# A change to a kernel

A Trainium2 kernel in raw Bass. Each change is traced through the code before it is run; then its result is given, and at the end why.

## The inputs

From the reference program:

~~~python
kernel_name = 'mk_macaron_d2_jaxref_r8_f95d7f'
~~~

The reference program's inputs, by name, type and shape:

~~~text
L0_attn_x: float32 [32, 256, 128]
L0_attn_Wq: float32 [128, 128]
L0_attn_bq: float32 [128]
L0_attn_Wd: float32 [128, 32]
L0_attn_bd: float32 [32]
L0_attn_Wu: float32 [32, 256]
L0_attn_bu: float32 [256]
L0_attn_Wo: float32 [128, 128]
L0_attn_bo: float32 [128]
L0_ffn_weight: float32 [128, 128]
L0_ffn_aux_weight1: float32 [128, 128]
L0_ffn_aux_weight2: float32 [128, 128]
L0_ffn_bias: float32 [128]
L1_attn_Q: float32 [64, 128, 16]
L1_attn_K: float32 [64, 128, 16]
L1_attn_V: float32 [64, 128, 16]
L1_attn_W: float32 [128, 64, 16]
L1_ffn_w_freq_real: float32 [128, 128]
L1_ffn_w_freq_imag: float32 [128, 128]
L1_ffn_bias: float32 [128]
~~~

## The kernel

This version passes the check below. Parts that the changes do not touch are left out, as marked.

~~~python
import concourse.bass as bass
import numpy as np
from concourse import mybir
from contextlib import ExitStack
F32 = mybir.dt.float32
F32R = mybir.dt.float32r
BF16 = mybir.dt.bfloat16
ALU = mybir.AluOpType
ACT = mybir.ActivationFunctionType
AX = mybir.AxisListType
B, T, D = 32, 256, 128
P = 128
TILES = B * T // P
BT = T // P
G = 16
GT = TILES // G
GB = B // G
GW = GT * D
H0, R = 16, 32
E0 = D // H0
H, DQ, DV = 16, 64, 64
PAIRS = H // 2
# ... lines 23 to 26 left out
OUT_SCALE = 1.0 / H
# ... lines 28 to 39 left out
def count(n):
    return n.i * n.step + n.base if isinstance(n, Count) else n
# ... lines 42 to 46 left out
    last = (G - LEAD) // 2
    before = []
# ... lines 49 to 61 left out
        before = stages
    for t in range(G - LEAD, G):
        turn(before, t)
def batches(eng, batch):
    batch(0, 0, first=True)
    batch(1, 1)
    with eng.bass.Fori(1, B // 2 - 1, engines=[eng.engine], head_slot={eng.engine: 0}) as i:
        for j in range(2):
            batch(Count(i, 2, j), j)
    batch(B - 2, 0)
    batch(B - 1, 1, last=True)
def has_batch(b):
    return isinstance(b, Count) or b < B
def above_0(n):
    return isinstance(n, Count) or n > 0
def build(nc, x, Wq, bq, Wd, bd, Wu, bu, Wo, bo, W1, W2, W3, ffn_bias, Q, K, V, W, w_re, w_im, fft_bias, dft, out):
    ctx = ExitStack()
    with ctx:
        def sb(name, shape, dt=F32):
            return ctx.enter_context(nc.sbuf_tensor(name, shape, dt))
        def sem(name):
            return ctx.enter_context(nc.semaphore(name))
        x_all = sb("x_all", [P, TILES * D])
        ident = sb("ident", [P, P])
        mask = sb("mask", [P, T])
        ones_bf = sb("ones_bf", [P, 512], BF16)
        head_mask = sb("head_mask", [P, GB, P])
        wq_s = sb("wq_s", [P, D]); wd_s = sb("wd_s", [P, R]); wu_s = sb("wu_s", [R, 2 * D])
        bd_s = sb("bd_s", [R, 1]); wo_s = sb("wo_s", [P, D])
        w123_s = sb("w123_s", [P, 3, D]); wre_s = sb("wre_s", [P, D]); wim_s = sb("wim_s", [P, D])
# ... lines 92 to 98 stand in the diff
        wt_s = sb("wt_s", [P, 3, D])
        w23 = sb("w23", [P, D]); wc = sb("wc", [P, D])
        wkv_hi = sb("wkv_hi", [P, 2 * D], F32R); wkv_lo = sb("wkv_lo", [P, 2 * D], F32R)
        wq_hi = sb("wq_hi", [P, D], F32R); wq_lo = sb("wq_lo", [P, D], F32R); bq_col = sb("bq_col", [P, 1])
        abT = sb("abT", [P, 2, D]); circ = sb("circ", [P, D])
        bias_bf = sb("bias_bf", [P, 5 * D], BF16)
        kvrow = sb("kvrow", [1, 2 * D])
# ... lines 106 to 112 stand in the diff
        neg_mean = sb("neg_mean", [P, 2, GT]); shift = sb("shift", [P, 2, GT])
        act_pause = sb("act_pause", [P, 2])
        pause = sb("pause", [P, 7])
        z_bst = sb("z_bst", [P, BT, 6]); z_mv = sb("z_mv", [P, BT, 2]); z_veps = sb("z_veps", [P, BT])
        z_rstd = sb("z_rstd", [P, BT]); z_xn = sb("z_xn", [P, BT * D]); z_xT = sb("z_xT", [P, T])
# ... lines 118 to 139 stand in the diff
        pool_const = sem("pool_const");
        su_pe = sem("su_pe"); su_ev = sem("su_ev"); su_row = sem("su_row"); bias_ready = sem("bias_ready")
        su_hi = sem("su_hi"); su_lo = sem("su_lo"); w_heads_ready = sem("w_heads_ready")
        stats_done = sem("stats_done"); mv_ready = sem("mv_ready")
        pool_step = sem("pool_step"); rstd_ready = sem("rstd_ready")
        shift_ready = sem("shift_ready"); neg_mean_ready = sem("neg_mean_ready")
        xn_ready = sem("xn_ready"); xn_act_ready = sem("xn_act_ready"); tr_done = sem("tr_done"); xT_ready = sem("xT_ready"); xllo_ready = sem("xllo_ready"); wlin_ready = sem("wlin_ready")
        mm_done = sem("mm_done"); th_ready = sem("th_ready"); x_ready = sem("x_ready")
        q_done = sem("q_done"); kv_done = sem("kv_done"); ek_ready = sem("ek_ready"); eq_ready = sem("eq_ready"); v0_ready = sem("v0_ready"); phk_ready = sem("phk_ready"); phq_ready = sem("phq_ready")
        ctx_done = sem("ctx_done"); cbd_ready = sem("cbd_ready"); nd_done = sem("nd_done")
        den_ready = sem("den_ready"); zr_ready = sem("zr_ready"); y0_ready = sem("y0_ready"); y0t_done = sem("y0t_done"); yT0_ready = sem("yT0_ready")
        qk_done = sem("qk_done"); qk_out = sem("qk_out"); qkhi_ready = sem("qkhi_ready"); qklo_ready = sem("qklo_ready")
# ... lines 152 to 158 stand in the diff
        z_rstd_ready = sem("z_rstd_ready"); z_xn_ready = sem("z_xn_ready"); z_tr_done = sem("z_tr_done")
        z_xT_ready = sem("z_xT_ready"); out_ready = sem("out_ready"); out_done = sem("out_done")
        block = ctx.enter_context(nc.Block())
        FFN_LOADS, SMALL_LOADS, BIAS_LOADS = 3, 9, 4
        X_LOADS = (0, 2, 5, G)
        def xg(g, t=0, n=GT):
            return x_all[:, bass.ds(count(g * GW + t * D), n * D)]
        def xb(b, t=0, n=BT):
            return x_all[:, bass.ds(count(b * (BT * D) + t * D), n * D)]
# ... lines 168 to 173 left out
        V_BANKS, W_BANKS = (4, 7), (0, 6)
        BANK_QK, BANK_S, BANK_X, BANK_T, BANK_Y = 0, 1, 5, 6, 7
        FIRST_V_BANKS = (BANK_X, BANK_T)
        FFN1, LIN, FFN2, SPEC1 = range(4)
        SOFT = 4 * G
        ACT_TILES = {FFN1: 2, LIN: 3, FFN2: 2, SPEC1: 2}
# ... lines 180 to 186 stand in the diff
            def tiles_of(a, b0, b1):
                return a[b0:b1].rearrange("b (t p) d -> p (b t) d", p=P)
            for k, w in enumerate((W1, W2, W3)):
                sp.dma_start(w123_s[:, k, :], w).then_inc(in_ffn, 16)
            for loaded, g0, g1 in zip(in_x, X_LOADS, X_LOADS[1:]):
# ... lines 192 to 195 left out
                sp.dma_start(x_all[:, g0 * GW:g1 * GW].rearrange("p (t d) -> p t d", d=D), tiles_of(x, g0 * GB, g1 * GB)).then_inc(loaded, 16)
# ... lines 197 to 207 left out
        def _(pool):
            nc.gpsimd.memset(ident[:], 0.0).then_inc(pool_step, 1)
# ... lines 210 to 219 left out
            nc.gpsimd.affine_select(out=mask[:], in_=mask[:], compare_op=ALU.is_ge, fill=MASKED, base=P,
                                    pattern=[[-1, T]], channel_multiplier=1).then_inc(pool_const, 1)
# ... lines 222 to 228 left out
            def inv_std(n, j, w):
# ... lines 230 to 234 left out
                if w == GT:
                    nc.gpsimd.tensor_tensor(neg_mean[:, j, :], mv[:, j, :, 0], minus_1[:], ALU.mult).then_inc(neg_mean_ready, 1)
# ... lines 237 to 239 left out
                if w == GT:
                    pool.wait_ge(rstd_ready, count(n + 1))
                    pool.wait_ge(neg_mean_ready, count(n + 1))
                    nc.gpsimd.tensor_tensor(shift[:, j, :], neg_mean[:, j, :], rstd[:, j, :], ALU.mult).then_inc(shift_ready, 1)
            def g_inv_std(phase):
                return lambda g, j: inv_std(g + phase * G, j, GT)
            phases(pool, [[(5, g_inv_std(phase))] for phase in (FFN1, LIN, FFN2, SPEC1)])
            def scale_probs(n, j, buf):
                pool.wait_ge(rinv_ready, count(n + 1))
                r = rinv[:, j, :].rearrange("p (h q) -> p h q", h=2)
                nc.gpsimd.tensor_tensor(pr[:, buf, :, 0, :], pr[:, buf, :, 0, :],
                                        r[:, :, 0:1].to_broadcast([P, 2, P]), ALU.mult)
                nc.gpsimd.tensor_tensor(pr[:, buf, :, 1:3, :].rearrange("p h b k -> p h (b k)"),
                                        pr[:, buf, :, 1:3, :].rearrange("p h b k -> p h (b k)"),
                                        r[:, :, 1:2].to_broadcast([P, 2, 2 * P]), ALU.mult).then_inc(pn_ready, 1)
            pool.wait_ge(in_vw, 32)
            nc.gpsimd.tensor_copy(w_heads.rearrange("d (h v) -> d h v", h=H),
                                  w_raw.rearrange("d (v h) -> d h v", h=H)).then_inc(w_heads_ready, 1)
            def z_inv_std(b):
                pool.wait_ge(z_mv_ready, count(b + 1))
                if above_0(b):
                    pool.wait_ge(z_xn_ready, count(BT * b))
                nc.gpsimd.tensor_tensor(z_veps[:], z_mv[:, :, 1], eps_t[:, 0:BT], ALU.add).then_inc(z_veps_ready, 1)
                pool.wait_ge(z_veps_ready, count(b + 1))
# ... lines 264 to 277 stand in the diff
            nc.vector.memset(bias_bf[:], 0.0)
            nc.vector.memset(kvrow[:], 0.0)
            steps = [0]
            def rowstep(ins):
                steps[0] += 1
                ins.then_inc(su_row, 1)
                dve.wait_ge(su_row, count(steps[0]))
            def split(cur, at, n):
                for part in range(3):
                    piece = bias_bf[32 * part:32 * part + 1, at:at + n]
                    rowstep(nc.vector.tensor_copy(piece, cur))
                    if part < 2:
                        nxt = rest[:, part, 0:n]
                        rowstep(nc.vector.tensor_copy(nxt, piece))
                        rowstep(nc.vector.tensor_tensor(nxt, cur, nxt, ALU.subtract))
                        cur = nxt
            def bias_parts():
                dve.wait_ge(in_bias, 16 * BIAS_LOADS)
                rowstep(nc.vector.tensor_scalar(rows[:, FFT_B:FFT_B + D], rows[:, FFT_B:FFT_B + D], 0.5, None, ALU.mult))
                split(rows[:, 0:3 * D], 0, 3 * D)
                nc.vector.memset(kvrow[:, 0:1], 0.0).then_inc(bias_ready, 1)
            def bias_of_keys_values():
                dve.wait_ge(su_ev, 5)
                nc.vector.tensor_tensor(wkv_lo[:], ps[:, 4, 0:2 * D], wkv_hi[:].bitcast(F32), ALU.subtract)
                nc.vector.tensor_tensor(wq_lo[:], wq_s[:], wq_hi[:].bitcast(F32), ALU.subtract).then_inc(wlin_ready, 1)
# ... lines 303 to 330 left out
            def g_stats(phase):
                def f(g, j):
                    if phase == FFN1 and isinstance(g, int) and g in X_LOADS:
                        dve.wait_ge(in_x[X_LOADS.index(g)], 16)
# ... lines 335 to 338 left out
            def add_tanh(k):
                def f(g, j):
                    dve.wait_ge(th_ready, count(g + (k * G + 1)))
                    nc.vector.scalar_tensor_tensor(out=xg(g), in0=th[:, j, :], scalar=0.5, in1=xg(g),
                                                   op0=ALU.mult, op1=ALU.add).then_inc(x_ready, 1)
# ... lines 344 to 361 left out
            def x_lin_low(g, j):
# ... lines 363 to 366 left out
                nc.vector.tensor_tensor(xl_lo[:, j, :], ps[:, 0, :], xl_hi[:, j, :].bitcast(F32), ALU.subtract).then_inc(xllo_ready, 1)
            def context_mask(g, j):
# ... lines 369 to 373 left out
                nc.vector.tensor_tensor(cbd[:, :, P:], head_mask[:].rearrange("p b (h e) -> p b h e", e=E0)[:, :, :, 0],
                                        c[:, :, P:P + 1].to_broadcast([P, GB, H0]), ALU.mult).then_inc(cbd_ready, 1)
            def z_and_y(g, j):
# ... lines 377 to 383 left out
                nc.vector.tensor_tensor(y0[:].rearrange("p t (h e) -> p t h e", e=E0),
                                        num_den[:, :, 0:P].rearrange("p t (h e) -> p t h e", e=E0),
                                        zr[:].unsqueeze(3).to_broadcast([P, GT, H0, E0]), ALU.mult).then_inc(y0_ready, 1)
# ... lines 387 to 396 left out
            def x_low(b, j):
# ... lines 398 to 400 left out
                nc.vector.tensor_tensor(x_lo[:, j, :], ps[:, BANK_X, 0:T], x_hi[:, j, :].bitcast(F32), ALU.subtract).then_inc(xlo_ready, 1)
            def qk_low(n, j):
# ... lines 403 to 405 left out
                nc.vector.tensor_tensor(qk_lo[:, j], qk_raw[:, P:] if j == 0 else ps[:, BANK_QK, P:],
                                        qk_hi[:, j].bitcast(F32), ALU.subtract).then_inc(qklo_ready, 1)
# ... lines 408 to 424 left out
            def probs_T(n, j):
                dve.wait_ge(pt_done, count(n + 1))
                if above_0(n - 1):
                    dve.wait_ge(pv_done, count(n - 1))
                nc.vector.tensor_copy(pT[:, j].rearrange("p h b q -> p (h b q)")[:, 0:512],
                                      ps[:, BANK_T, :]).then_inc(pTa_ready, 1)
            def values_copy(b, j, c):
                dve.wait_ge(v_done, count(4 * b + (c + 1)))
                if c == 0:
                    if above_0(PAIRS * (b - 1)):
                        dve.wait_ge(pv_done, count(PAIRS * (b - 1)))
                nc.vector.tensor_copy(vv[:, j, c % 2, 512 * (c // 2):512 * (c // 2) + 512], ps[:, BANK_X, :]).then_inc(v_ready, 1)
            def add_z(b, w_after=None):
                dve.wait_ge(w_done, count(b + 1 if w_after is None else w_after))
                nc.vector.tensor_tensor(xb(b), ps[:, BANK_X, 0:BT * D], xb(b), ALU.add).then_inc(x_ready, 1)
            def add_spectral(b, w_after):
                dve.wait_ge(w_done, count(w_after))
                nc.vector.tensor_tensor(xb(b), ps[:, BANK_X, BT * D:], xb(b), ALU.add).then_inc(out_ready, 1)
            def z_stats(b):
                dve.wait_ge(x_ready, count(b + (SOFT + 1)))
                nc.vector.memset(pause[:, 6:7], 0.0)
                for t in range(BT):
# ... lines 447 to 450 left out
                for t in range(BT):
                    last = nc.vector.bn_aggr(z_mv[:, t, :], z_bst[:, t, :])
                last.then_inc(z_mv_ready, 1)
            def z_norm(b, t):
# ... lines 455 to 458 left out
                nc.vector.tensor_scalar(z_xn[:, t * D:(t + 1) * D], xb(b, t, 1), z_mv[:, t, 0:1],
                                        z_rstd[:, t:t + 1], ALU.subtract, ALU.mult).then_inc(z_xn_ready, 1)
            def qk_weights_low():
                for i in range(4):
                    dve.wait_ge(su_hi, count(i + 1))
                    at = slice(512 * (i % 2), 512 * (i % 2) + 512)
                    nc.vector.scalar_tensor_tensor(out=wqk_lo[:, i // 2, at], in0=ps[:, i, :], scalar=QK_SCALES[i // 2],
                                                   in1=wqk_hi[:, i // 2, at].bitcast(F32),
                                                   op0=ALU.mult, op1=ALU.subtract).then_inc(su_lo, 1)
            def v_low():
                for i in range(2):
# ... lines 470 to 481 stand in the diff
            mask_scores(0, 0)
            mask_scores(1, 1)
            def batch(b, jb, first=False, last=False):
                for p in range(0, PAIRS, 2):
# ... lines 486 to 489 left out
                    if p == LN_TURN and has_batch(b + 2):
                        ln_soft_stats(b + 2, jb)
                    if p == Z_TURN and not first:
                        z_stats(b - 1)
                    if p == X_TURN and not last:
                        x_low(b + 1, 1 - jb)
                    if p == 0:
                        values_copy(b, jb, 2)
                    if p == V_TURN and not last:
                        values_copy(b + 1, 1 - jb, 0)
                    if not (first and p == 0):
                        probs_T(n - 1, 1)
# ... lines 502 to 504 left out
                        z_norm(b - 2, 1)
                    if p + 1 == LN_TURN + 3 and has_batch(b + 2):
# ... lines 507 to 517 stand in the diff
                        mask_scores(n + 3, 1)
            batches(dve, batch)
            z_norm(B - 2, 0)
            z_norm(B - 2, 1)
            probs_T(B * PAIRS - 1, 1)
            add_spectral(B - 2, B)
            add_z(B - 1, B + 1)
            z_stats(B - 1)
            z_norm(B - 1, 0)
            z_norm(B - 1, 1)
            add_spectral(B - 1, B + 2)
        @block.scalar
        def _(act):
# ... lines 531 to 535 left out
            nc.scalar.copy(wt_s[:, 0:2, :].rearrange("p a d -> p (a d)"), ps[:, 0, 0:2 * D]).then_inc(su_ev, 1)
            act.wait_ge(su_pe, 2)
            nc.scalar.copy(w23[:], ps[:, 2, 0:D]).then_inc(su_ev, 1)
            act.wait_ge(su_pe, 3)
            nc.scalar.copy(wc[:], ps[:, 3, 0:D]).then_inc(su_ev, 1)
            def small_out():
                act.wait_ge(su_pe, 4)
                nc.scalar.copy(wt_s[0:R, 2, :], ps[0:R, 2, 0:D])
                nc.scalar.copy(abT[:, 0, :], ps[:, 3, 0:D])
                nc.scalar.mul(abT[:, 1, :], ps[:, 3, D:2 * D], -1.0).then_inc(su_ev, 1)
                act.wait_ge(su_pe, 5)
                nc.scalar.copy(wkv_hi[:], ps[:, 4, 0:2 * D])
                nc.scalar.copy(wq_hi[:], wq_s[:])
                nc.scalar.mul(circ[:], ps[:, 2, D:2 * D], 0.5 / D).then_inc(su_ev, 1)
            def qk_weights_high():
                for i in range(4):
                    act.wait_ge(su_pe, count(6 + i))
                    nc.scalar.mul(wqk_hi[:, i // 2, 512 * (i % 2):512 * (i % 2) + 512], ps[:, i, :], QK_SCALES[i // 2]).then_inc(su_hi, 1)
            def v_high():
                for i in range(2):
                    act.wait_ge(su_pe, count(10 + i))
                    nc.scalar.copy(v_hi[:, 512 * i:512 * i + 512], ps[:, V_BANKS[i], :]).then_inc(su_hi, 1)
# ... lines 558 to 564 stand in the diff
                    act.wait_ge(shift_ready, count(n + 1))
                    if above_0(n - 1):
                        act.wait_ge(tr_done, count(n - 1))
                    nc.scalar.copy(act_pause[:, j:j + 1], shift[:, j, 0:1])
                    for t in range(GT - ACT_TILES[phase], GT):
# ... lines 570 to 573 left out
            def xT_out(phase):
                def f(g, j):
# ... lines 576 to 582 left out
                    if phase == LIN:
                        nc.scalar.copy(xl_hi[:, j, :], ps[:, 0, :]).then_inc(xT_ready, 1)
                    else:
                        nc.scalar.copy(xT[:, j, :], ps[:, j, :]).then_inc(xT_ready, 1)
# ... lines 587 to 594 left out
            def exp_k(g, j):
# ... lines 596 to 598 left out
                nc.scalar.activation(ek[:], kv[:, :, 0:P], ACT.Exp, bias=-1.0).then_inc(ek_ready, 1)
            def values_lin(g, j):
                if above_0(g):
                    act.wait_ge(ctx_done, count(g))
                nc.scalar.copy(vones[:, :, 0:P], kv[:, :, P:2 * P]).then_inc(v0_ready, 1)
            def exp_q(g, j):
# ... lines 605 to 608 left out
                nc.scalar.activation(rq[:], ps[:, LIN_Q, :], ACT.Relu, bias=bq_col[:]).then_inc(eq_ready, 1)
            def y0T_out(g, j):
                act.wait_ge(y0t_done, count(g + 1))
                act.wait_ge(mm_done, count(g + G))
                nc.scalar.copy(yT0[:], ps[:, y_turned(g), :]).then_inc(yT0_ready, 1)
# ... lines 614 to 618 left out
            def x_high(b, j):
# ... lines 620 to 622 left out
                nc.scalar.copy(x_hi[:, j, :], ps[:, BANK_X, 0:T]).then_inc(xhi_ready, 1)
            def qk_whole(n):
                act.wait_ge(qk_done, count(n + 1))
                if above_0(n - 1):
                    act.wait_ge(qklo_ready, count(n - 1))
                    act.wait_ge(s_done, count(2 * n - 2))
                nc.scalar.copy(qk_raw[:], ps[:, BANK_QK, :]).then_inc(qk_out, 1)
            def qk_high_even(n, evens):
# ... lines 631 to 633 left out
                nc.scalar.copy(qk_hi[:, 0], qk_raw[:, P:]).then_inc(qkhi_ready, 1)
            def qk_high_odd(n):
# ... lines 636 to 638 left out
                nc.scalar.copy(qk_odd[:], ps[:, BANK_QK, :].rearrange("p (s k) -> p s k", s=2)[:, :, 0:P])
                nc.scalar.copy(qk_hi[:, 1], ps[:, BANK_QK, P:]).then_inc(qkhi_ready, 1)
            def exp_head(n, j, h, buf):
# ... lines 642 to 648 left out
                for qt in range(2):
                    w = (qt + 1) * P
                    at = 2 * h + qt
                    dst = pr[:, buf, h, 0, :] if qt == 0 else pr[:, buf, h, 1:3, :].rearrange("p b k -> p (b k)")
                    last = nc.scalar.activation(dst, ps[:, BANK_S + 2 * j + h, qt * P:qt * P + w], ACT.Exp,
                                                bias=neg_max[:, j, at:at + 1], scale=-1.0, accum_out=rsum[:, j, at:at + 1])
                last.then_inc(exp_ready, 1)
            def probs_T(n, j):
                act.wait_ge(pt_done, count(n + 1))
                if above_0(n - 1):
                    act.wait_ge(pv_done, count(n - 1))
                nc.scalar.copy(pT[:, j].rearrange("p h b q -> p (h b q)")[:, 512:768], ps[:, BANK_Y, j * T:(j + 1) * T]).then_inc(pTb_ready, 1)
            def values_out(b, j, c, bank=BANK_X):
                act.wait_ge(v_done, count(4 * b + (c + 1)))
                if c == 0:
# ... lines 664 to 683 stand in the diff
                    act.wait_ge(w_done, count(b + 1 if w_after is None else w_after))
                nc.scalar.copy(z_xT[:], ps[:, BANK_X, T:2 * T]).then_inc(z_xT_ready, 1)
            qk_weights_high()
# ... lines 687 to 689 left out
            qk_whole(0)
# ... lines 691 to 694 left out
            exp_head(0, 0, 0, 0)
            exp_head(0, 0, 1, 0)
            def batch(b, jb, first=False, last=False):
# ... lines 698 to 710 stand in the diff
                        qk_high_even(n + 2, b * (PAIRS // 2) + (p // 2 + 2))
                    exp_head(n + 1, 1, 0, pr_of(p + 1))
                    if not (first and p == 0):
# ... lines 714 to 733 stand in the diff
            mm, tr = nc.tensor.matmul, nc.tensor.transpose
            wu_kv = wu_s[:].rearrange("r (h s e) -> r s h e", s=2, e=E0)
            pe.wait_ge(pool_const, 3)
            pe.wait_ge(in_ffn, 16 * FFN_LOADS)
            tr(ps[:, 0, 0:D], w123_s[:, 0, :], ident[:])
            tr(ps[:, 0, D:2 * D], w123_s[:, 1, :], ident[:]).then_inc(su_pe, 1)
            pe.wait_ge(su_ev, 1)
            mm(ps[:, 2, 0:D], wt_s[:, 1, :], w123_s[:, 2, :], start=True, stop=True).then_inc(su_pe, 1)
            pe.wait_ge(su_ev, 2)
            mm(ps[:, 3, 0:D], wt_s[:, 0, :], w23[:], start=True, stop=True).then_inc(su_pe, 1)
            pe.wait_ge(su_ev, 3)
            def small_products():
                pe.wait_ge(in_small, 16 * SMALL_LOADS)
                tr(ps[0:R, 2, 0:D], wd_s[:], ident[:])
                cos, sin, nsin = (dft_s[:, k, :] for k in range(3))
                mm(ps[:, 3, 0:D], wre_s[:], cos, start=True, stop=False, skip_group_check=True)
                mm(ps[:, 3, 0:D], wim_s[:], sin, start=False, stop=True, skip_group_check=True)
                mm(ps[:, 3, D:2 * D], wim_s[:], cos, start=True, stop=False, skip_group_check=True)
                mm(ps[:, 3, D:2 * D], wre_s[:], nsin, start=False, stop=True, skip_group_check=True).then_inc(su_pe, 1)
                pe.wait_ge(su_ev, 4)
                for s in range(2):
                    mm(ps[:, 4, s * D:(s + 1) * D], wt_s[0:R, 2, :], wu_kv[:, s], start=True, stop=True)
                for s in range(2):
                    mm(ps[0:1, 7, s * D:(s + 1) * D], bd_s[:], wu_kv[:, s], start=True, stop=True)
                mm(ps[:, 2, D:2 * D], abT[:, 0, :], cos, start=True, stop=False, skip_group_check=True)
                mm(ps[:, 2, D:2 * D], abT[:, 1, :], sin, start=False, stop=True, skip_group_check=True).then_inc(su_pe, 1)
# ... lines 760 to 773 left out
            def out_weights():
                pe.wait_ge(w_heads_ready, 1)
                pe.wait_ge(su_lo, 1)
# ... lines 777 to 805 left out
            def product(phase, w, bias, freed, before):
                def f(g, j):
# ... lines 808 to 815 left out
                    mm(bank.rearrange("p (t d) -> p t d", d=D), ones_bf[:, 0:P], bias_rows(bias, D), start=True, stop=False,
                       skip_group_check=True)
                    for t in range(GT):
                        last = mm(bank[:, t * D:(t + 1) * D], xT[:, j, t * P:(t + 1) * P], w, start=False, stop=True,
                                  skip_group_check=True)
                    last.then_inc(mm_done, 1)
                return f
            def keys_values(g, j):
# ... lines 824 to 827 left out
                if isinstance(g, int) and g == 0:
                    pe.wait_ge(su_ev, 5)
                    pe.wait_ge(wlin_ready, 1)
                    pe.wait_ge(bias_ready, 2)
                for k in range(2):
                    bank = ps[:, LIN_KV + k, :]
                    mm(bank.rearrange("p (t d) -> p t d", d=2 * D), ones_bf[:, 0:P], bias_rows(KV_B, 2 * D), start=True, stop=False,
                       skip_group_check=True)
                    for t in range(2):
                        at, o = slice((2 * k + t) * P, (2 * k + t + 1) * P), bank[:, t * 2 * D:(t + 1) * 2 * D]
# ... lines 838 to 841 left out
            def queries(g, j):
# ... lines 843 to 847 left out
                mm(o, wq_lo[:], xl_hi[:, j, :], start=False, stop=True, skip_group_check=True).then_inc(q_done, 1)
# ... lines 849 to 877 left out
            def lin_project_out(g, j):
                pe.wait_ge(yT0_ready, count(g + 1))
                pe.wait_ge(x_ready, count(g + G))
                mm(ps[:, LIN_O, :].rearrange("p (t d) -> p t d", d=D), ones_bf[:, 0:P], bias_rows(BO_B, D), start=True, stop=False,
                   skip_group_check=True)
                for t in range(GT):
                    last = mm(ps[:, LIN_O, t * D:(t + 1) * D], yT0[:, t * P:(t + 1) * P], wo_s[:], start=False, stop=True,
                              skip_group_check=True)
# ... lines 886 to 892 left out
            def x_transpose(b, j):
                pe.wait_ge(xn_ready, count(b + (SOFT + 1)))
                for t in range(BT):
                    last = tr(ps[:, BANK_X, t * P:(t + 1) * P], xn[:, j, t * D:(t + 1) * D], ident[:])
                last.then_inc(tr_done, 1)
            def qk_product(n, p, jb, j):
                of_pair = slice(p * 2 * DQ, (p + 1) * 2 * DQ)
# ... lines 900 to 905 left out
            def scores(n, jb, j):
# ... lines 907 to 913 left out
                for k, (q, key) in enumerate(((qk_hi, qk_hi), (qk_hi, qk_lo), (qk_lo, qk_hi))):
                    for h in range(2):
                        of_head = slice(h * DQ, (h + 1) * DQ)
                        last = mm(ps[:, BANK_S + 2 * j + h, P:P + T], q[of_head, j, 0:P], key[of_head, j, P:],
                                  start=(k == 0), stop=(k == 2), skip_group_check=True)
                        if k == 2:
                            last.then_inc(s_done, 1)
            def probs_transpose(n, j, buf, y_calls):
# ... lines 922 to 924 left out
                for k in range(6):
                    if k == 4 and above_0(n):
                        pe.wait_ge(pTb_ready, count(n))
                        pe.wait_ge(y_ready, count(y_calls))
                    to = ps[:, BANK_T, k * P:(k + 1) * P] if k < 4 else ps[:, BANK_Y, j * T + (k - 4) * P:j * T + (k - 3) * P]
                    last = tr(to, pr[:, buf, k // 3, k % 3, :], ident[:])
                last.then_inc(pt_done, 1)
            def values(b, j, c, bank=BANK_X):
                at = slice(512 * (c // 2), 512 * (c // 2) + 512)
                tok = slice((c % 2) * P, (c % 2 + 1) * P)
                mm(ps[:, bank, :], x_hi[:, j, tok], v_hi[:, at], start=True, stop=False, skip_group_check=True)
                mm(ps[:, bank, :], x_hi[:, j, tok], v_lo[:, at], start=False, stop=False, skip_group_check=True)
                mm(ps[:, bank, :], x_lo[:, j, tok], v_hi[:, at], start=False, stop=True, skip_group_check=True).then_inc(v_done, 1)
            def products(n, p, jb, j, half):
                pe.wait_ge(pTa_ready, count(n + 1))
                pe.wait_ge(pTb_ready, count(n + 1))
                for kt in range(BT):
                    for k in range(2):
                        h = 2 * p + k
                        last = mm(ps[k * DV:(k + 1) * DV, BANK_Y, half * T + kt * P:(half + 1) * T], vv[:, jb, kt, h * DV:(h + 1) * DV],
# ... lines 945 to 957 stand in the diff
                for t in range(BT):
                    last = tr(ps[:, BANK_X, T + t * P:T + (t + 1) * P], z_xn[:, t * D:(t + 1) * D], ident[:])
                last.then_inc(z_tr_done, 1)
            def spectral_product(b):
                o = ps[:, BANK_X, BT * D:]
                mm(o.rearrange("p (t d) -> p t d", d=D), ones_bf[:, 0:P],
                   bias_bf[:, FFT_B:FFT_B + D].unsqueeze(1).to_broadcast([P, BT, D]), start=True, stop=False, skip_group_check=True)
                for t in range(BT):
                    last = mm(o[:, t * D:(t + 1) * D], z_xT[:, t * P:(t + 1) * P], circ[:], start=False, stop=True,
                              skip_group_check=True)
                last.then_inc(w_done, 1)
            qk_weights()
            pe.wait_ge(x_ready, 4 * G)
            x_transpose(0, 0)
            v_weights()
# ... lines 973 to 983 stand in the diff
            scores(0, 0, 0)
            scores(1, 0, 1)
# ... lines 986 to 997 stand in the diff
                        else:
                            pe.wait_ge(qk_out, count(b * (PAIRS // 2) + (p // 2 + 2)))
                        qk_product(n + 2, (p + 2) % PAIRS, jb if p + 2 < PAIRS else 1 - jb, j)
# ... lines 1001 to 1015 stand in the diff
                            pe.wait_ge(x_ready, count(b + SOFT))
                        if above_0(b - 1):
                            pe.wait_ge(out_ready, count(b - 1))
                    if p > V_TURN and not last:
                        pe.wait_ge(v_ready, count(4 * (b + 1) + (p - V_TURN)))
                    if p >= V_TURN and not last:
# ... lines 1022 to 1027 stand in the diff
                            scores(n + 2, jb if p + 2 < PAIRS else 1 - jb, 1)
                        pe.wait_ge(pTb_ready, count(n))
                        if p > 1:
                            products(n - 2, p - 2, jb, 1, 0)
                        elif not first:
                            products(n - 2, PAIRS - 1, 1 - jb, 1, 0)
                        products(n - 1, p - 1, jb, 0, 1)
            batches(pe, batch)
            pe.wait_ge(out_ready, B - 2)
            spectral_transpose(B - 2)
            probs_transpose(B * PAIRS - 1, 1, pr_of(PAIRS - 1), B * PAIRS // 2)
            pe.wait_ge(z_xT_ready, B - 1)
# ... lines 1040 to 1046 stand in the diff
_INS = ["L0_attn_x", "L0_attn_Wq", "L0_attn_bq", "L0_attn_Wd", "L0_attn_bd", "L0_attn_Wu", "L0_attn_bu",
        "L0_attn_Wo", "L0_attn_bo", "L0_ffn_weight", "L0_ffn_aux_weight1", "L0_ffn_aux_weight2", "L0_ffn_bias",
        "L1_attn_Q", "L1_attn_K", "L1_attn_V", "L1_attn_W", "L1_ffn_w_freq_real", "L1_ffn_w_freq_imag", "L1_ffn_bias"]
# ... lines 1050 to 1052 left out
def kernel(**inputs):
# ... lines 1054 to 1063 left out
    args.append(nc.dram_tensor("out", (B, T, D), F32, kind="ExternalOutput").ap())
# ... lines 1065 to 1067 left out
~~~

## The check

Each version is built for the chip and then run in the instruction-level simulator with its race detector on. The run must end, and the outputs must be finite and agree with the reference within bounds. A version can fail by a data race, a semaphore race, a deadlock, NaN or inf, wrong values, a read of memory that it has not written, or a refusal by the build. The simulator fills memory that was never written with NaN and refuses most reads of bytes that still belong to an earlier tile.

## Change 1, to the kernel above

~~~diff
--- before.py
+++ after.py
@@ -92,7 +92,7 @@
         dft_s = sb("dft_s", [P, 3, D])
         rows = sb("rows", [1, 5 * D])
         FFN_B, FFT_B, BO_B, KV_B = 0, D, 2 * D, 3 * D
-        space = sb("space", [P, 2 * BT * H * DV + 2 * PAIRS * T])
+        space = sb("space", [P, 3 * D * H + 2 * DV * H])
         q_raw, k_raw, v_raw = (space[0:DQ, k * D * H:(k + 1) * D * H] for k in range(3))
         w_raw = space[:, 3 * D * H:3 * D * H + DV * H]
         w_heads = space[:, 3 * D * H + DV * H:3 * D * H + 2 * DV * H]
@@ -106,7 +106,9 @@
         rest = sb("rest", [1, 2, 3 * D])
         wqk_hi = sb("wqk_hi", [P, 2, H * DQ], F32R); wqk_lo = sb("wqk_lo", [P, 2, H * DQ], F32R)
         v_hi = sb("v_hi", [P, H * DV], F32R); v_lo = sb("v_lo", [P, H * DV], F32R)
-        wz = sb("wz", [P, PAIRS, D])
+        wz_hi = sb("wz_hi", [P, PAIRS, D], F32R);
+        y_hi = sb("y_hi", [P, 2 * PAIRS * T], F32R); y_lo = sb("y_lo", [P, 2 * PAIRS * T], F32R)
+        oT = sb("oT", [P, T])
         half_neg = sb("half_neg", [P, GT]); eps_t = sb("eps_t", [P, GT])
         bst = sb("bst", [P, 2, GT, 6]); mv = sb("mv", [P, 2, GT, 2])
         veps = sb("veps", [P, 2, GT]); rstd = sb("rstd", [P, 2, GT]); minus_1 = sb("minus_1", [P, GT])
@@ -118,22 +120,25 @@
         xn = sb("xn", [P, 2, GW])
         xT = sb("xT", [P, 2, GW])
         th = sb("th", [P, 2, GW])
-        xl_hi = sb("xl_hi", [P, 2, GW], F32R); xl_lo = sb("xl_lo", [P, 2, GW], F32R)
-        eq = sb("eq", [P, GW]); rq = sb("rq", [P, GW]); ek = sb("ek", [P, GT, P])
-        phq = sb("phq", [P, 2, GW]); phk = sb("phk", [P, GT, P])
+        xl_hi = y_hi[:, 0:2 * GW].rearrange("p (i n) -> p i n", i=2)
+        xl_lo = sb("xl_lo", [P, 2, GW], F32R)
+        pr = sb("pr", [P, 3, 2, 3, P])
+        eq = pr[:, 0].rearrange("p e k q -> p (e k q)")[:, 0:GW]; rq = pr[:, 1].rearrange("p e k q -> p (e k q)")[:, 0:GW]
+        phk = pr[:, 2].rearrange("p e k q -> p (e k) q")[:, 0:GT, :]
+        phq = sb("phq", [P, 2, GW])
+        pT = sb("pT", [P, 2, 2, 3, P])
+        ek, y0, yT0 = (pT.rearrange("p i e k q -> p (i e k) q")[:, GT * i:GT * (i + 1), :] for i in range(3))
+        yT0 = yT0.rearrange("p t n -> p (t n)")
         vones = sb("vones", [P, GT, P + 1])
         cbd = sb("cbd", [P, GB, P + H0])
         den = sb("den", [P, GT, H0]); zr = sb("zr", [P, GT, H0])
-        y0 = sb("y0", [P, GT, P]); yT0 = sb("yT0", [P, GW])
+        wz_lo = xl_lo.rearrange("p i (h d) -> p (i h) d", d=D)
+        y_raw = phq
         x_hi = sb("x_hi", [P, 2, T], F32R); x_lo = sb("x_lo", [P, 2, T], F32R)
         qk_raw = sb("qk_raw", [P, 2 * T]); qk_odd = sb("qk_odd", [P, 2, P])
         qk_hi = sb("qk_hi", [P, 2, P + T], F32R); qk_lo = sb("qk_lo", [P, 2, P + T], F32R)
         neg_max = sb("neg_max", [P, 2, 4]); rsum = sb("rsum", [P, 2, 4]); rinv = sb("rinv", [P, 2, 4])
-        pr = sb("pr", [P, 3, 2, 3, P])
-        pT = sb("pT", [P, 2, 2, 3, P])
         vv = space[:, 0:2 * BT * H * DV].rearrange("p (r t n) -> p r t n", r=2, t=BT)
-        y_ring = space[:, 2 * BT * H * DV:]
-        yT = y_ring.rearrange("p (r a t) -> p r a t", r=2, a=PAIRS)
         ps = ctx.enter_context(nc.psum_tensor("ps", [P, 8, 512], F32))
         in_x = [sem(f"in_x{k}") for k in range(3)]; in_ffn = sem("in_ffn")
         in_small = sem("in_small"); in_bias = sem("in_bias"); in_qk = sem("in_qk"); in_vw = sem("in_vw")
@@ -152,7 +157,7 @@
         s_done = sem("s_done"); max_ready = sem("max_ready"); exp_ready = sem("exp_ready")
         rinv_ready = sem("rinv_ready"); pn_ready = sem("pn_ready"); pt_done = sem("pt_done")
         pTa_ready = sem("pTa_ready"); pTb_ready = sem("pTb_ready")
-        pv_done = sem("pv_done"); y_ready = sem("y_ready")
+        pv_done = sem("pv_done"); y_ready = sem("y_ready"); yhi_ready = sem("yhi_ready"); ylo_ready = sem("ylo_ready"); o_done = sem("o_done"); o_ready = sem("o_ready")
         v_done = sem("v_done"); v_ready = sem("v_ready"); w_done = sem("w_done")
         xhi_ready = sem("xhi_ready"); xlo_ready = sem("xlo_ready")
         z_stats_done = sem("z_stats_done"); z_mv_ready = sem("z_mv_ready"); z_veps_ready = sem("z_veps_ready")
@@ -180,7 +185,12 @@
         X_TURN, LN_TURN, W_TURN, V_TURN, Z_TURN = 2, 4, 3, 6, 6
         def pr_of(p):
             return 0 if p % 2 == 0 else 1 + p % PAIRS // 2 % 2
-        W_STEPS = ((0, 6), (6, 12), (12, 16))
+        W_PAIRS = ((0, 3), (3, 6), (6, 8))
+        def y_places(jb, p):
+            at = jb * PAIRS + p - 1
+            if at > 0:
+                return [(slice((at - 1) * T, (at + 1) * T), slice(0, 2 * T))]
+            return [(slice((2 * PAIRS - 1) * T, 2 * PAIRS * T), slice(0, T)), (slice(0, T), slice(T, 2 * T))]
         QK_SCALES = (SCORE_SCALE, 1.0)
         @block.sync
         def _(sp):
@@ -264,14 +274,32 @@
                 nc.gpsimd.tensor_tensor(z_rstd[:], z_veps[:], half_neg[:, 0:BT], ALU.pow).then_inc(z_rstd_ready, 1)
             inv_std(SOFT, 0, BT)
             inv_std(SOFT + 1, 1, BT)
+            def y_low(b, jb, p, calls):
+                pool.wait_ge(yhi_ready, count(calls))
+                if p == 1 and above_0(b - 1):
+                    pool.wait_ge(o_done, count(b - 1))
+                for to, at in y_places(jb, p):
+                    last = nc.gpsimd.tensor_tensor(y_lo[:, to], y_raw[:, (p + 1) // 2 % 2, at], y_hi[:, to].bitcast(F32), ALU.subtract)
+                last.then_inc(ylo_ready, 1)
             def batch(b, jb, first=False, last=False):
                 for p in range(PAIRS):
                     scale_probs(b * PAIRS + p, p % 2, pr_of(p))
+                    if p == 0 and not first:
+                        y_low(b - 1, 1 - jb, PAIRS - 3, b * (PAIRS // 2) - 1)
+                    if p == 2 and not first:
+                        y_low(b - 1, 1 - jb, PAIRS - 1, b * (PAIRS // 2))
+                    if p == 4 or p == 6:
+                        y_low(b, jb, p - 3, b * (PAIRS // 2) + (p // 2 - 1))
                     if p == LN_TURN and has_batch(b + 2):
                         inv_std(b + (SOFT + 2), jb, BT)
                     if p == Z_TURN and not first:
                         z_inv_std(b - 1)
             batches(pool, batch)
+            y_low(B - 1, 1, PAIRS - 3, B * (PAIRS // 2) - 1)
+            y_low(B - 1, 1, PAIRS - 1, B * (PAIRS // 2))
+            pool.wait_ge(yhi_ready, B * (PAIRS // 2) + 1)
+            nc.gpsimd.tensor_tensor(y_lo[:, (2 * PAIRS - 1) * T:], y_raw[:, 1, 0:T], y_hi[:, (2 * PAIRS - 1) * T:].bitcast(F32),
+                                    ALU.subtract).then_inc(ylo_ready, 1)
             z_inv_std(B - 1)
         @block.vector
         def _(dve):
@@ -470,12 +498,19 @@
                     dve.wait_ge(su_hi, count(4 + i + 1))
                     nc.vector.tensor_tensor(v_lo[:, 512 * i:512 * i + 512], ps[:, V_BANKS[i], :],
                                             v_hi[:, 512 * i:512 * i + 512].bitcast(F32), ALU.subtract).then_inc(su_lo, 1)
+            def w_low():
+                for i in range(2):
+                    dve.wait_ge(su_hi, count(6 + i + 1))
+                    nc.vector.scalar_tensor_tensor(out=wz_lo[:, 4 * i:4 * i + 4, :].rearrange("p h d -> p (h d)"), in0=ps[:, W_BANKS[i], :],
+                                                   scalar=OUT_SCALE, in1=wz_hi[:, 4 * i:4 * i + 4, :].rearrange("p h d -> p (h d)").bitcast(F32),
+                                                   op0=ALU.mult, op1=ALU.subtract).then_inc(su_lo, 1)
             ln_soft_stats(0, 0)
             ln_soft_norm(0, 0)
             ln_soft_stats(1, 1)
             qk_weights_low()
             x_low(0, 0)
             v_low()
+            w_low()
             ln_soft_norm(1, 1)
             qk_low(0, 0)
             qk_low(1, 1)
@@ -507,11 +542,11 @@
                         ln_soft_norm(b + 2, jb)
                     if not (last and p == PAIRS - 2):
                         qk_low(n + 3, 1)
+                    probs_T(n, 0)
                     if p + 1 == W_TURN + 2 and not first:
                         add_z(b - 1)
                         if above_0(b - 1):
                             add_spectral(b - 2, b)
-                    probs_T(n, 0)
                     inv_sum(n + 1, 1)
                     if not (last and p == PAIRS - 2):
                         mask_scores(n + 2, 0)
@@ -558,7 +593,7 @@
             def w_out():
                 for i in range(2):
                     act.wait_ge(su_pe, count(12 + i))
-                    nc.scalar.mul(wz[:, 4 * i:4 * i + 4, :].rearrange("p h d -> p (h d)"), ps[:, W_BANKS[i], :], OUT_SCALE).then_inc(su_ev, 1)
+                    nc.scalar.mul(wz_hi[:, 4 * i:4 * i + 4, :].rearrange("p h d -> p (h d)"), ps[:, W_BANKS[i], :], OUT_SCALE).then_inc(su_hi, 1)
             def act_norm(phase):
                 def f(g, j):
                     n = g + phase * G
@@ -664,20 +699,29 @@
                     if above_0(PAIRS * (b - 1)):
                         act.wait_ge(pv_done, count(PAIRS * (b - 1)))
                 nc.scalar.copy(vv[:, j, c % 2, 512 * (c // 2):512 * (c // 2) + 512], ps[:, bank, :]).then_inc(v_ready, 1)
-            def y_out(b, jb, p, first=False):
+            def y_out(b, p, calls):
                 act.wait_ge(pv_done, count(b * PAIRS + p))
+                if above_0(calls - 2):
+                    act.wait_ge(ylo_ready, count(calls - 2))
+                nc.scalar.copy(y_raw[:, (p + 1) // 2 % 2, :], ps[:, BANK_Y, :]).then_inc(y_ready, 1)
+            def y_high(b, jb, p, first=False):
                 if p == 1 and above_0(b - 1):
-                    act.wait_ge(w_done, count(b - 1))
-                at = jb * PAIRS + p - 1
-                if at > 0:
-                    nc.scalar.copy(y_ring[:, (at - 1) * T:(at + 1) * T], ps[:, BANK_Y, :]).then_inc(y_ready, 1)
-                else:
-                    if not first:
-                        nc.scalar.copy(yT[:, 1, PAIRS - 1, :], ps[:, BANK_Y, 0:T])
-                    nc.scalar.copy(yT[:, 0, 0, :], ps[:, BANK_Y, T:2 * T]).then_inc(y_ready, 1)
+                    act.wait_ge(o_done, count(b - 1))
+                places = y_places(jb, p)
+                if first and p == 1:
+                    places = places[1:]
+                    nc.scalar.copy(y_hi[:, (2 * PAIRS - 1) * T:], y_raw[:, 1, 0:T])
+                for to, at in places:
+                    last = nc.scalar.copy(y_hi[:, to], y_raw[:, (p + 1) // 2 % 2, at])
+                last.then_inc(yhi_ready, 1)
             def last_y_out():
                 act.wait_ge(pv_done, B * PAIRS)
-                nc.scalar.copy(yT[:, 1, PAIRS - 1, :], ps[:, BANK_Y, 0:T]).then_inc(y_ready, 1)
+                act.wait_ge(ylo_ready, B * (PAIRS // 2) - 1)
+                nc.scalar.copy(y_raw[:, 1, 0:T], ps[:, BANK_Y, 0:T]).then_inc(y_ready, 1)
+                nc.scalar.copy(y_hi[:, (2 * PAIRS - 1) * T:], y_raw[:, 1, 0:T]).then_inc(yhi_ready, 1)
+            def o_out(b):
+                act.wait_ge(o_done, count(b + 1))
+                nc.scalar.copy(oT[:], ps[:, BANK_X, 0:T]).then_inc(o_ready, 1)
             def z_xT_out(b, w_after=None):
                 act.wait_ge(z_tr_done, count(b + 1))
                 if above_0(b):
@@ -698,13 +742,13 @@
                 for p in range(0, PAIRS, 2):
                     n = b * PAIRS + p
                     if p > 0:
-                        y_out(b, jb, p - 1, first)
+                        y_out(b, p - 1, b * (PAIRS // 2) + p // 2)
                     elif not first:
-                        y_out(b - 1, 1 - jb, PAIRS - 1)
+                        y_out(b - 1, PAIRS - 1, b * (PAIRS // 2))
+                    if not (last and p == PAIRS - 2):
+                        qk_whole(n + 2)
                     if p == X_TURN and not last:
                         x_high(b + 1, 1 - jb)
-                    if not (last and p == PAIRS - 2):
-                        qk_whole(n + 2)
                     if p == X_TURN and above_0(b - 1):
                         z_xT_out(b - 2)
                     if not (last and p == PAIRS - 2):
@@ -714,20 +758,28 @@
                         probs_T(n - 1, 1)
                     if not (last and p == PAIRS - 2):
                         qk_high_odd(n + 3)
+                    if p + 1 == W_TURN + 2 and not first:
+                        o_out(b - 1)
                     exp_head(n + 1, 1, 1, pr_of(p + 1))
                     if p == 0:
                         values_out(b, jb, 3)
                     if p == V_TURN and not last:
                         values_out(b + 1, 1 - jb, 1)
                     probs_T(n, 0)
+                    if p > 0:
+                        y_high(b, jb, p - 1, first)
+                    elif not first:
+                        y_high(b - 1, 1 - jb, PAIRS - 1)
                     if not (last and p == PAIRS - 2):
                         exp_head(n + 2, 0, 0, 0)
                         exp_head(n + 2, 0, 1, 0)
             batches(act, batch)
-            y_out(B - 1, 1, PAIRS - 1)
+            y_out(B - 1, PAIRS - 1, B * (PAIRS // 2))
+            y_high(B - 1, 1, PAIRS - 1)
             z_xT_out(B - 2)
             probs_T(B * PAIRS - 1, 1)
             last_y_out()
+            o_out(B - 1)
             z_xT_out(B - 1, B + 1)
         @block.tensor
         def _(pe):
@@ -945,13 +997,22 @@
                                   pT[:, j, k, 0:2, :] if kt == 0 else pT[:, j, k, 2, :], start=(kt == 0), stop=(kt == 1),
                                   skip_group_check=True)
                 last.then_inc(pv_done, 1)
-            def project_out(b, j, steps, only=False):
-                pe.wait_ge(y_ready, count(PAIRS // 2 * (b + 1) + 1))
-                for k in range(*steps):
-                    t, p = k // PAIRS, k % PAIRS
-                    last = mm(ps[:, BANK_X, t * D:(t + 1) * D], yT[:, j, p, t * P:(t + 1) * P], wz[:, p, :],
-                              start=(p == 0), stop=(p == PAIRS - 1), skip_group_check=True)
-                if (only or not above_0(b)) and steps[1] == BT * PAIRS:
+            def project_out(b, j, pairs):
+                calls = PAIRS // 2 * (b + 1)
+                for p in range(*pairs):
+                    if p in (0, 3, 5, 7):
+                        pe.wait_ge(ylo_ready, count(calls + (-2, -1, 0, 1)[(0, 3, 5, 7).index(p)]))
+                    of_pair = slice((j * PAIRS + p) * T, (j * PAIRS + p + 1) * T)
+                    mm(ps[:, BANK_X, 0:T], wz_hi[:, p, :], y_hi[:, of_pair], start=(p == 0), stop=False, skip_group_check=True)
+                    mm(ps[:, BANK_X, 0:T], wz_hi[:, p, :], y_lo[:, of_pair], start=False, stop=False, skip_group_check=True)
+                    last = mm(ps[:, BANK_X, 0:T], wz_lo[:, p, :], y_hi[:, of_pair], start=False, stop=(p == PAIRS - 1), skip_group_check=True)
+                if pairs[1] == PAIRS:
+                    last.then_inc(o_done, 1)
+            def out_transpose(b, only=False):
+                pe.wait_ge(o_ready, count(b + 1))
+                for t in range(BT):
+                    last = tr(ps[:, BANK_X, t * D:(t + 1) * D], oT[:, t * P:(t + 1) * P], ident[:])
+                if only or not above_0(b):
                     last.then_inc(w_done, 1)
             def spectral_transpose(b):
                 pe.wait_ge(z_xn_ready, count(BT * b + BT))
@@ -973,11 +1034,10 @@
             out_weights()
             pe.wait_ge(su_lo, 4)
             pe.wait_ge(xlo_ready, 1)
-            pe.wait_ge(su_ev, 6)
+            pe.wait_ge(su_lo, 7)
             qk_product(0, 0, 0, 0)
-            pe.wait_ge(su_lo, 6)
             values(0, 0, 0)
-            pe.wait_ge(su_ev, 7)
+            pe.wait_ge(su_lo, 8)
             values(0, 0, 1, FIRST_V_BANKS[1])
             pe.wait_ge(qk_out, 1)
             qk_product(1, 1, 0, 1)
@@ -986,12 +1046,6 @@
             def batch(b, jb, first=False, last=False):
                 for p in range(PAIRS):
                     n, j = b * PAIRS + p, p % 2
-                    if p == X_TURN:
-                        pe.wait_ge(v_ready, count(4 * (b + 1)))
-                        if above_0(b - 1):
-                            spectral_transpose(b - 2)
-                        if not last:
-                            x_transpose(b + 1, 1 - jb)
                     if not (last and p >= PAIRS - 2):
                         if p % 2 == 0:
                             pe.wait_ge(qklo_ready, count(n + 2))
@@ -1001,15 +1055,19 @@
                     if p < 2:
                         pe.wait_ge(v_ready, count(4 * b + (p + 2)))
                         values(b, jb, p + 2)
+                    if p == X_TURN:
+                        pe.wait_ge(v_ready, count(4 * (b + 1)))
+                        if above_0(b - 1):
+                            spectral_transpose(b - 2)
+                        if not last:
+                            x_transpose(b + 1, 1 - jb)
                     if p == W_TURN and not first:
                         if not last:
                             pe.wait_ge(xlo_ready, count(b + 2))
                         if above_0(b - 1):
                             pe.wait_ge(z_xT_ready, count(b - 1))
-                    if W_TURN <= p < W_TURN + len(W_STEPS) and not first:
-                        project_out(b - 1, 1 - jb, W_STEPS[p - W_TURN])
-                    if p == W_TURN + len(W_STEPS) - 1 and above_0(b - 1):
-                        spectral_product(b - 2)
+                    if W_TURN <= p < W_TURN + len(W_PAIRS) and not first:
+                        project_out(b - 1, 1 - jb, W_PAIRS[p - W_TURN])
                     if p == V_TURN and not last:
                         pe.wait_ge(xlo_ready, count(b + 2))
                         if not first:
@@ -1022,6 +1080,10 @@
                         values(b + 1, 1 - jb, p - V_TURN)
                     if not (first and p == 0):
                         probs_transpose(n - 1, 1 - j, pr_of(p - 1), b * (PAIRS // 2) + p // 2)
+                    if p == W_TURN + len(W_PAIRS) - 1 and not first:
+                        out_transpose(b - 1)
+                        if above_0(b - 1):
+                            spectral_product(b - 2)
                     if p % 2 == 1:
                         if not (last and p == PAIRS - 1):
                             scores(n + 1, jb if p + 1 < PAIRS else 1 - jb, 0)
@@ -1040,7 +1102,8 @@
             spectral_product(B - 2)
             products(B * PAIRS - 1, PAIRS - 1, 1, 1, 0)
             pe.wait_ge(out_ready, B - 1)
-            project_out(B - 1, 1, (0, BT * PAIRS), only=True)
+            project_out(B - 1, 1, (0, PAIRS))
+            out_transpose(B - 1, only=True)
             spectral_transpose(B - 1)
             pe.wait_ge(z_xT_ready, B)
             spectral_product(B - 1)
~~~

### Trace

1. Diff in order.
 - `space` gets a new size expression. `wz` becomes `wz_hi` plus `wz_lo` (on `xl_lo`), and `y_hi`, `y_lo`, `oT` are new.
 - `xl_hi` moves onto `y_hi`; `eq`, `rq`, `phk` onto `pr`; `ek`, `y0`, `yT0` onto `pT`; `y_raw` is `phq`.
 - Semaphores `yhi_ready`, `ylo_ready`, `o_done`, `o_ready` are new, with `W_PAIRS` and `y_places`.
 - Pool gains `y_low`. Vector gains `w_low`, and `probs_T(n, 0)` moves ahead of `add_z`.
 - Scalar: `w_out` signals `su_hi`; `y_out` is split into `y_out` and `y_high`; `o_out` is added; `qk_whole` goes ahead of `x_high`.
 - Tensor: `project_out` yields [D, T] in bank 5, `out_transpose` is added, the X_TURN block moves, and startup waits change to `su_lo` 7 and 8.

2. Space. `space` was 4096+4096 = 8192 floats and is now 6144+2048 = 8192, so `w_heads` and `vv` (4096) still fit. Declared floats: 38,242 through `oT`, 137 small statistics, 512 for `z_xn`/`z_xT`, 4096 for `xn`, `xT`, `th`, `xl_lo`, 4864 for `pr`, `phq`, `pT`, 932 for `vones`, `cbd`, `den`, `zr`, 3328 for the x and qk buffers, 24 for the rest. Total 52,135 floats = 208,540 bytes. The Trainium skill (SBUF) gives 224 KiB less 16 KiB, or 212,992 bytes. About 4.4 KB remains, more than padding of the small tensors takes.

3. Aliases. `pT` has 12 tiles of 128, cut 4+4+4; `pr[:, 2]` has 6 and uses 4; `xl_lo` is 1024 floats, equal to 8×128. All are used in the LIN phase. Soft-phase writes follow scores, which Tensor issues after `pe.wait_ge(x_ready, 4 * G)`. `w_low` writes `wz_lo` after `su_hi` 7, which follows late Tensor products. Nothing overlaps.

4. Startup. `su_lo` counts 4 (qk), 2 (v), 2 (w). Bank 0 is overwritten by `qk_product(0)` after `su_lo` 7, hence after `w_low` read it. Bank 6 waits for 8. `su_hi` 7 and 8 come from `w_out`. `w_low` has one PSUM input. Closed.

5. Does project_out wait for the right halves? For batch b', calls = 4b'+4. Pairs 0–2 need call 4b'+2 = calls-2; pairs 3,4 need calls-1; pairs 5,6 need calls; pair 7 needs calls+1. The tuple (-2,-1,0,1) matches. At b'=31: 126, 127, 128, 129, the last from Pool's final `tensor_tensor`.

6. Slots of `y_raw`: p=1,3,5,7 give 1,0,1,0, equal to calls%2. Reuse waits for `ylo_ready` ≥ calls-2. `last_y_out` (call 129, slot 1) waits for 127. Ring reuse waits for `o_done` ≥ b-1 on both Scalar and Pool. The first trip copies bank 7 columns 0:T, earlier filled by `probs_transpose(0)`, and writes `y_hi[:, 15T:]` too, so Pool reads nothing unwritten.

7. Can the middle trip lock? At Tensor p=5, pair 7 needs `ylo_ready` 4b+1, from Pool p=4 after `scale_probs(8b+4)`. That head's exponentials stand at the end of Scalar p=2 and its scores at Tensor p=3. Scalar p=4 reaches `o_out(b-1)` after `qk_high_odd(8b+7)`, whose product Tensor issues before the last part of the projection. Tensor then issues `probs_transpose(8b+4)`, needing `pTb_ready` and `y_ready` given before `o_out`; then `out_transpose`. Vector takes `probs_T(n, 0)` before `add_z`, matching that order. The `inv_sum(n, 0)` line is left out, but its input is available by then. No cycle appears in the printed lines.

8. Bank 5. Projection writes 0:T after `xlo_ready` b+2, or after `v_ready` in the last batch. `o_out` reads after `o_done`; `out_transpose` overwrites after `o_ready`. `spectral_product` starts with no group open, and `add_z` waits for its `w_done`. The tail reaches B, B+1, B+2 as Vector expects. Closed.

9. Scalar writes `y_raw` in `y_out` and reads it back in `y_high`. What orders them? `y_high` has no wait on `y_ready`. In the batch it follows Scalar's `probs_T(n, 0)`, which waits for `pt_done` ≥ n+1. The transpose of n is issued at Tensor p+1, with `pe.wait_ge(y_ready, count(y_calls))` and y_calls = 4b+(p+1)//2 = 4b+p/2, exactly the call `y_out` made in this trip. Batch 5, p=2: `y_out` is call 21, and the transpose waits for 21. So `pt_done` carries the completion of the write, and the in-loop read is ordered.

10. The tail has no such chain. `y_out(B - 1, PAIRS - 1, B * (PAIRS // 2))` is call 128, and `y_high(B - 1, 1, PAIRS - 1)` comes directly after it, reading `y_raw` slot 0. `p == 1` is false, so it executes no wait. The transpose that waits for `y_ready` 128 is met by Scalar only in the later `probs_T(B * PAIRS - 1, 1)`. In `last_y_out`, `nc.scalar.copy(y_raw[:, 1, 0:T], ...)` is followed at once by a copy from the same bytes to `y_hi`, again with no wait on `y_ready` 129.

11. Does issue order on Scalar suffice? The queue is FIFO for starts, but the Trainium skill (VectorE, "The DRAIN you can't avoid") says the DRAIN does not make a same-engine read after write safe, names a stale ScalarE accumulator operand among its measurements, and says AWS's compiler treats such a read as needing a semaphore. The kernel holds to this elsewhere: `rowstep` waits after each copy, Pool waits for `z_veps_ready`, and `z_stats` waits for Vector's own `x_ready`. The two tail reads are the places without an ordering edge.

12. Remaining operands. `y_low` is SBUF only on Pool, legal. The matmuls pair F32R with F32R; N=256 fits a bank. The product [D, T] turned back by `ident` gives token rows, so the mathematics holds.

13. Weighing: counts, space, banks and loop order all close. The tail pairs are unordered on every schedule. A race detector that requires completion between same-engine write and read should report `y_raw` at `y_high(B - 1, ...)`. The remaining doubt is whether adjacent in-order Scalar copies are accepted. The forecast is a data race.

Verdict before the run: it fails with a data race (chance of passing: 30 in 100).

### Result

The version failed with a data race.

~~~text
RaceCondition: Single-core race (core 0)
READ(phq) without proper synchronization with prior op WRITE(phq) which is Activation instruction #2626, but this READ is only synchronized with Activation instructions through #2624.
Prior Instruction I-5409 : ACT TensorCopy wait:S[ylo_ready]>=126 out=[dt.float32@phq_set:[[1024, 128], [1, 512]]] in=[dt.float32@ps_set+3584:[[4096, 128], [1, 512]]]  update:S[y_ready]++1
Current Instruction I-5410 : ACT TensorCopy out=[dt.float32r@y_hi_set+3328:[[4096, 128], [1, 512]]] in=[dt.float32@phq_set:[[1024, 128], [1, 512]]]  update:S[yhi_ready]++1
~~~

## Trying a fix

Step 10 found it. I-5409 is `y_out` call 128, with `ylo_ready` >= 126 and output `phq` (`y_raw`); I-5410 is the tail's `y_high`. Completion of `y_ready` 128 must precede that read, and 129 the twin read in `last_y_out`; both are mended.

~~~diff
--- before.py
+++ after.py
@@ -719,4 +719,5 @@
                 act.wait_ge(ylo_ready, B * (PAIRS // 2) - 1)
                 nc.scalar.copy(y_raw[:, 1, 0:T], ps[:, BANK_Y, 0:T]).then_inc(y_ready, 1)
+                act.wait_ge(y_ready, B * (PAIRS // 2) + 1)
                 nc.scalar.copy(y_hi[:, (2 * PAIRS - 1) * T:], y_raw[:, 1, 0:T]).then_inc(yhi_ready, 1)
             def o_out(b):
@@ -776,4 +777,5 @@
             batches(act, batch)
             y_out(B - 1, PAIRS - 1, B * (PAIRS // 2))
+            act.wait_ge(y_ready, B * (PAIRS // 2))
             y_high(B - 1, 1, PAIRS - 1)
             z_xT_out(B - 2)
~~~

Each new wait follows the increment it needs on the same engine, so neither can deadlock. The counts are 128 after the full batches and 129 after `last_y_out`. Increment 129 comes after the wait for 128, so no semaphore race is added. No buffer or count changes. The remaining doubt is a later fault in the tail, such as in `oT`, bank 5 or the numerical result, which the stopped run had not yet reached. Chance of passing: 87 in 100.

The patched version passed the check.

The pass confirms in the simulator (the patched version was not run on a chip) that both waits reach their counts, 128 and 129, without deadlock, and that the later tail holds no further fault that the check finds. The patch cures the fault: each reread now waits for its own write. It gives up only Scalar's freedom to start those two copies before the writes complete. Neither hunk was tested alone. The counts in the text before the run need one correction: `y_ready` stands at 127 when the loop of batches ends, and the `y_out` after the loop brings it to 128. The wait for 128 could also stand inside `y_high`, with the call number passed in; the reread in `last_y_out` does not go through `y_high` and needs its own wait.

## Why change 1 failed

The rule comes from the message: a read needs synchronization with the completion of the write, even on one engine. The Trainium skill on VectorE agrees that queue order does not make a same-engine read after write safe. Before the change, Scalar copied PSUM straight into `y_ring` and did not reread those bytes. The skill's ScalarE measurement is an accumulator output used as a scale, not two plain copies, so harm on a chip stays unclear (not run).

The trace in hindsight. The forecast was right. Steps 9 to 11 decided it, and they hold: step 9 showed that the loop has a chain through `pt_done`, step 10 that the tail has none, and step 11 gave the rule. The result settles the doubt in step 13: the detector does not accept adjacent in-order Scalar copies of which the second reads what the first wrote, with no wait between them. The second pair that step 10 named, in `last_y_out`, is not in the message; the patched version adds a wait for 129 there, and no run shows whether that pair alone would fail. The pass also bears out, for the simulator, the counts, space total, banks and aliases. Step 7 rested partly on the left-out `inv_sum` lines and marked this.

To carry over. When an engine rereads its own result, as when a copy out of PSUM is split in two, check each call site, also those after the loop, for a wait that implies the completion of the write, either directly or by a chain through another engine.
